# A change to a kernel

A Trainium2 kernel in raw Bass. Each change is traced through the code before it is run; then its result is given, and at the end why.

## The inputs

From the reference program:

~~~python
kernel_name = 'mk_flamingo_gated_d1_seqx_r8_5054a7'
~~~

The reference program's inputs, by name, type and shape:

~~~text
x: float32 [8, 128, 512]
ctx_4096: float32 [8, 128, 512]
mask_BxSxS2_bk0: bool [8, 128, 128]
g_xattn: float32 [1]
g_ffn: float32 [1]
L0_xattn_position_bias: float32 [32, 128, 128]
L0_xattn_ln_weight: float32 [512]
L0_xattn_w_q: float32 [4096, 512]
L0_xattn_w_k: float32 [4096, 512]
L0_xattn_w_v: float32 [4096, 512]
L0_xattn_w_out: float32 [512, 4096]
L0_ffn_router_w: float32 [512, 16]
L0_ffn_router_b: float32 [16]
L0_ffn_router_bias: float32 [16]
L0_ffn_ew1: float32 [16, 512, 128]
L0_ffn_eb1: float32 [16, 128]
L0_ffn_ew2: float32 [16, 512, 128]
L0_ffn_eb2: float32 [16, 128]
L0_ffn_ew3: float32 [16, 128, 512]
L0_ffn_eb3: float32 [16, 512]
L0_ffn_sw1: float32 [512, 256]
L0_ffn_sb1: float32 [256]
L0_ffn_sw2: float32 [512, 256]
L0_ffn_sb2: float32 [256]
L0_ffn_sw3: float32 [256, 512]
L0_ffn_sb3: float32 [512]
~~~

## The kernel

This version passes the check below. Parts that the changes do not touch are left out, as marked.

~~~python
from contextlib import ExitStack
import concourse.bass as bass
from concourse import mybir
F32 = mybir.dt.float32
F32R = mybir.dt.float32r
I32 = mybir.dt.int32
U8 = mybir.dt.uint8
ALU = mybir.AluOpType
ACT = mybir.ActivationFunctionType
AX = mybir.AxisListType
P = 128
B = 8
D = 512
C = D // P
T = B * P
H = 32
G = 4
NG = H // G
HALF = T // 2
BH = B // 2
E = 16
EG = 4
EM = E // EG
SH = 2
TOP = 2
NB = (TOP * T + E * (P - 1)) // P
NS = NB + 1
assert NS == H
POOL_ADDS = 7
GP = 32
W12 = 2 * C * P
EPS = 1e-5
BIG = 1e30
def need(eng, sem, count):
    if not isinstance(count, int) or count > 0:
        eng.wait_ge(sem, count)
def build(nc, x, ctxT, mask, gains, pbias, lnw, wqk, wv, wo, sw12, sw3, ew12, eb12, ew3, rw, rb, b3, out):
    with ExitStack() as stack:
        base = (nc.sbuf_base + 63) // 64 * 64
        top = [0]
        def place(name, shape, dtype, at=None):
            size = 1
            for n in shape[1:]:
                size *= n
            size = (size * (1 if dtype == U8 else 4) + 31) // 32 * 32
            if at is None:
                at, top[0] = top[0], top[0] + size
            return nc.alloc_sbuf_tensor_at(name, shape, dtype, offset=base + at)
        def room(size):
            at, top[0] = top[0], top[0] + size
            return at
        at_ctx_hi, at_ctx_lo = room(C * T * 4), room(C * T * 4)
        ctx_hi = place("ctx_hi", [P, C, T], F32R, at_ctx_hi)
        ctx_lo = place("ctx_lo", [P, C, T], F32R, at_ctx_lo)
        ctx_raw = place("ctx_raw", [P, C, T], F32, at_ctx_lo)
        at_wqk = room(4 * W12 * 4)
        wqk_hi = place("wqk_hi", [P, 2, 2, C, P], F32R, at_wqk)
        wqk_lo = place("wqk_lo", [P, 2, 2, C, P], F32R, at_wqk + 2 * W12 * 4)
        wqk_raw = place("wqk_raw", [P, 2, 2, C, P], F32, at_wqk + 2 * W12 * 4)
        at_wv = room(2 * C * D * 4)
        wv_hi = place("wv_hi", [P, C, D], F32R, at_wv)
        wv_lo = place("wv_lo", [P, C, D], F32R, at_wv + C * D * 4)
        wv_raw = place("wv_raw", [P, C, D], F32, at_wv + C * D * 4)
        at_xT = room(2 * C * T * 4)
        xT_hi = place("xT_hi", [P, C, T], F32R, at_xT)
        xT_lo = place("xT_lo", [P, C, T], F32R, at_xT + C * T * 4)
        acc = place("acc", [P, B, D], F32)
        at_wo = room(2 * G * D * 4)
        wo_hi = place("wo_hi", [P, G, D], F32R, at_wo)
        wo_lo = place("wo_lo", [P, G, D], F32R, at_wo + G * D * 4)
        wo_raw = place("wo_raw", [P, G, D], F32, at_wo + G * D * 4)
        at_v = room(B * G * P * 4)
        v_s = place("v_s", [P, B, G * P], F32, at_v)
        at_attn = room(2 * G * T * 4)
        attn_hi = place("attn_hi", [P, G, T], F32R, at_attn)
        attn_lo = place("attn_lo", [P, G, T], F32R, at_attn + G * T * 4)
        at_qk = room(2 * T * 4)
        qT = place("qT", [P, T], F32, at_qk)
        kT = place("kT", [P, T], F32, at_qk + T * 4)
        at_s = room(T * 4)
# ... lines 81 to 105 left out
        before = place("before", [P, P], F32)
# ... lines 107 to 140 left out
        def two(name, cols):
            at, cursor[0] = cursor[0], cursor[0] + 2 * cols * 4
            return [place(f"{name}{n}", [P, cols], F32, at + n * cols * 4) for n in range(2)]
# ... lines 144 to 148 left out
        assert cursor[0] <= at_attn + (2 * SH + 2) * T * 4
        y_pick = place("y_pick", [P, TOP, B, D], F32, at_ctx_hi)
        cursor = [at_wo]
        def small(name, shape, dtype=F32):
            size = 4
            for n in shape[1:]:
                size *= n
            at, cursor[0] = cursor[0], cursor[0] + (size + 31) // 32 * 32
            return place(name, shape, dtype, at)
# ... lines 158 to 173 left out
        gate_raw = small("gate_raw", [P, TOP, B])
        gate_f = small("gate_f", [P, TOP, B])
        block_no_i = small("block_no_i", [1, NS], I32)
        block_no = small("block_no", [1, NS])
# ... lines 178 to 185 left out
        def bank(name):
            return stack.enter_context(nc.psum_tensor(name, [P, D], F32))
# ... lines 188 to 193 left out
        ps_x = ps_turn + ps_score + ps_attn + ps_turn
        ps_x2 = ps_turn * (B // 2)
        ps_h1 = [ps_job[0], ps_attn[0]]
        ps_h2 = [ps_job[1], ps_attn[1]]
        x_slots = nc.dram_tensor("x_slots", (NS * P, D), F32, kind="Internal").ap()
        y_slots = nc.dram_tensor("y_slots", (NS * P, D), F32, kind="Internal").ap()
        x_slot_blocks = x_slots.rearrange("(b p) d -> b p d", p=P)
        y_slot_blocks = y_slots.rearrange("(b p) d -> b p d", p=P)
        def sem(name):
            return stack.enter_context(nc.semaphore(name))
# ... lines 204 to 245 left out
        xbT_psum, xbT_sbuf, hb_psum, hb_biased, silu_b_done, hb_gated, hbT_psum, hbT_sbuf, yb_psum, yb_sbuf = map(
            sem, ("xbT_psum", "xbT_sbuf", "hb_psum", "hb_biased", "silu_b_done", "hb_gated", "hbT_psum",
                  "hbT_sbuf", "yb_psum", "yb_sbuf"))
        gate_raw_ready, stores_known, gate_ready, y_scaled, first_added = map(
            sem, ("gate_raw_ready", "stores_known", "gate_ready", "y_scaled", "first_added"))
        b3_hi_done, b3_split, gates_hi_done = map(sem, ("b3_hi_done", "b3_split", "gates_hi_done"))
        final_ready, stored = sem("final_ready"), sem("stored")
        dve_chain = sem("dve_chain")
        block = stack.enter_context(nc.Block())
        def pair_loop(eng, step):
            step(0, 0, -1)
            step(1, 1, 0)
            step(2, 0, 0)
            with eng.Fori(1, NB // 2 - 2) as pair:
                step(2 * pair + 1, 1, pair)
                step(2 * pair + 2, 0, pair)
            for b in range(NB - 4, NB):
                step(b, b % 2, (b - 1) // 2)
        @block.sync
        def _(sp):
# ... lines 266 to 268 left out
            for t in range(B):
                sp.dma_start(acc[:, t], x[t]).then_inc(x_in[t], 16)
            sp.dma_start(wqk_raw[:, 0], wqk[0]).then_inc(wqk_in[0], 16)
            def load_step(g, j, first):
# ... lines 273 to 306 left out
            def load_x(b, k):
                sp.dma_start(xb[k][:], x_slot_blocks[b]).then_inc(xb_in[k], 16)
            def owner_of(b):
                return sp.value_load(owner[0:1, bass.ds(b, 1)], min_val=0, max_val=E - 1)
            def load_bias(e, k):
                sp.dma_start(bias_b[k][:], eb12[e].partition_broadcast(P)).then_inc(bias_b_in[k], 16)
            def store_y(b, k):
                sp.wait_ge(yb_sbuf, b + 1)
                sp.dma_start(y_slot_blocks[b], y_out[k][:]).then_inc(y_stored[k], 16)
            def block_step(b, k, pair):
                static = isinstance(b, int)
                if not (static and b + 1 >= NB):
                    e = owner_of(b + 1)
                    need(sp, hb_biased, b)
                    load_bias(e, 1 - k)
                if not (static and b + 4 >= NB):
                    sp.wait_ge(xbT_psum, b + 3)
                    load_x(b + 4, k)
                if not (static and b == 0):
                    store_y(b - 1, 1 - k)
            sp.wait_ge(h_psum, 4 * SH)
            def load_w3(n):
                some = slice(n * E // 4, (n + 1) * E // 4)
                sp.dma_start(w3_s[:, some], ew3[some].rearrange("e p d -> p e d")).then_inc(ew3_in, 16)
# ... lines 331 to 345 left out
            for t in range(B):
                sp.wait_ge(final_ready, t + 1)
                sp.dma_start(out[t], y_pick[:, 1, t]).then_inc(stored, 16)
            sp.wait_ge(stored, 16 * B)
        @block.gpsimd
        def _(pool):
# ... lines 352 to 363 left out
            def to_minus_half(dst, src, count):
                pool.wait_ge(var_ready, count)
                nc.gpsimd.tensor_tensor(dst, src, minus_half[:, 0:src.shape[1]], ALU.pow).then_inc(rstd_ready, 1)
            to_minus_half(rstd[:], rstd[:], 1)
            to_minus_half(rms[:], rms[:], 2)
            def bias_step(g, j, first):
                i = G * g + j
                if first and j == 0:
                    pool.wait_ge(mask_done, 1)
                pool.wait_ge(pos_in[j % 2], 16 * (2 * g + j // 2 + 1))
                need(pool, score_biased, 2 * i)
                nc.gpsimd.tensor_tensor(score_bias[:], mask_bias[:],
                                        pos_bias[:, j % 2].unsqueeze(1).broadcast_to([P, B, P]),
                                        ALU.add).then_inc(bias_ready, 1)
# ... lines 378 to 380 left out
                for j in range(G):
                    bias_step(g, j, False)
            for t in range(B):
                to_minus_half(rstd[:, t:t + 1], rstd[:, t:t + 1], 3 + t)
                pool.wait_ge(rstd_ready, 3 + t)
                nc.gpsimd.tensor_tensor(shift[:, t:t + 1], neg_mean[:, t:t + 1], rstd[:, t:t + 1],
                                        ALU.mult).then_inc(shift_ready, 1)
            pool.wait_ge(o_psum, B * NG)
            nc.gpsimd.iota(rank_i[:], pattern=[[0, B], [-1, E]], base=E, channel_multiplier=0).then_inc(rank_done, 1)
            nc.gpsimd.iota(block_no_i[:], pattern=[[1, NS]], base=0, channel_multiplier=0).then_inc(rank_done, 1)
            nc.gpsimd.memset(gates[:, 0:1, :], 1.0).then_inc(rank_done, 1)
            nc.gpsimd.memset(gates3[:], 0.0).then_inc(rank_done, 1)
            nc.gpsimd.iota(round_up_i[:], pattern=[[-1, 2]], base=1, channel_multiplier=0).then_inc(rank_done, 1)
            for n in range(2):
                nc.gpsimd.memset(scan[n][:, 0:E // 2], 0.0).then_inc(rank_done, 1)
            nc.gpsimd.memset(cum[:, 0, :], 0.0).then_inc(rank_done, 1)
            for padded in (masks_before, sums[0], sums[1]):
                nc.gpsimd.memset(padded[:, 0:B], 0.0).then_inc(rank_done, 1)
            pool.wait_ge(xn_ready, 2 * B)
            pool.wait_ge(cleared, 2 * 16 * NS)
            for n in range(TOP):
                pool.wait_ge(slots_ready, n + 1)
                for t in range(B):
                    nc.gpsimd.indirect_dma_start(
                        out=x_slots, out_offset=bass.IndirectOffsetOnAxis(ap=slot_i[n][:, t:t + 1], axis=0),
                        in_=x2n[:, t], in_offset=None, bounds_check=NB * P - 1, oob_is_err=False).then_inc(scattered, 16)
            pool.wait_ge(shared_added, B)
            pool.wait_ge(gate_raw_ready, 1)
            pool.wait_ge(stores_known, 1)
            stores = [pool.value_load(stores_i[0:1, k:k + 1], min_val=P, max_val=16 * NB) for k in range(2)]
            for k in range(2):
                pool.wait_ge(y_stored[k], stores[k])
            nc.gpsimd.tensor_tensor(gate_f[:].rearrange("p n t -> p (n t)"), gate_raw[:].rearrange("p n t -> p (n t)"),
                                    gain[:, 1:2].broadcast_to([P, TOP * B]), ALU.mult).then_inc(gate_ready, 1)
            def pick_up(t):
                for n in range(TOP):
                    nc.gpsimd.indirect_dma_start(
                        out=y_pick[:, n, t], out_offset=None, in_=y_slots,
                        in_offset=bass.IndirectOffsetOnAxis(ap=slot_i[n][:, t:t + 1], axis=0),
                        bounds_check=NB * P - 1, oob_is_err=False).then_inc(y_pick_in[t], 16)
            def add_first(t):
                pool.wait_ge(y_pick_in[t], 16 * TOP)
                nc.gpsimd.tensor_tensor(y_pick[:, 0, t], y_pick[:, 0, t], gate_f[:, 0, t:t + 1].broadcast_to([P, D]),
                                        ALU.mult).then_inc(y_scaled, 1)
                pool.wait_ge(y_scaled, t + 1)
                nc.gpsimd.tensor_tensor(acc[:, t], acc[:, t], y_pick[:, 0, t], ALU.add).then_inc(first_added, 1)
            pool.wait_ge(gate_ready, 1)
            for t in range(B):
                pick_up(t)
                if t >= 2:
                    add_first(t - 2)
            add_first(POOL_ADDS - 1)
        @block.tensor
        def _(pe):
            def three(psum, pairs, closed=True):
                n = len(pairs)
                for k, (l_hi, l_lo, r_hi, r_lo) in enumerate(pairs):
                    nc.tensor.matmul(psum, l_lo, r_hi, start=(k == 0), stop=False)
                    nc.tensor.matmul(psum, l_hi, r_lo, start=False, stop=False)
                    last = nc.tensor.matmul(psum, l_hi, r_hi, start=False, stop=(closed and k == n - 1))
                return last
            def cols(t, w=P):
                return slice(t * w, (t + 1) * w)
            def turn_tokens(src, t, psum):
                for c in range(C):
                    last = nc.tensor.transpose(psum[t][:, cols(c)], src[:, t, cols(c)], ident[:])
                last.then_inc(xT_psum, 1)
            def project_qk(g, j, which, half):
                hi, lo = (xT_hi, xT_lo) if which == 0 else (ctx_hi, ctx_lo)
                tok = cols(half, HALF)
                three(ps_job[half][:], [(wqk_hi[:, j % 2, which, c], wqk_lo[:, j % 2, which, c],
                                         hi[:, c, tok], lo[:, c, tok]) for c in range(C)]).then_inc(qk_psum, 1)
            def project_v(t):
                three(ps_job[t % 2][:], [(ctx_hi[:, c, cols(t)], ctx_lo[:, c, cols(t)], wv_hi[:, c], wv_lo[:, c])
                                         for c in range(C)]).then_inc(v_psum, 1)
            def project_out(t):
                three(ps_job[t % 2][:], [(attn_hi[:, s, cols(t)], attn_lo[:, s, cols(t)], wo_hi[:, s], wo_lo[:, s])
                                         for s in range(G)]).then_inc(o_psum, 1)
            def score(i):
                need(pe, qk_sbuf, 4 * i + 4)
                for half in range(2):
                    need(pe, score_biased, 2 * i - 1 + half)
                    for b in range(BH):
                        tok = cols(BH * half + b)
                        last = nc.tensor.matmul(ps_score[half][:, cols(b)], qT[:, tok], kT[:, tok], start=True, stop=True)
                    last.then_inc(score_psum, 1)
            def turn_probs(i):
                for half in range(2):
                    pe.wait_ge(probs_ready, 2 * i + 1 + half)
                    need(pe, pT_sbuf, 2 * i - 1 + half)
                    for b in range(BH):
                        last = nc.tensor.transpose(ps_turn[half][:, cols(b)], probs[:, half, b], ident[:])
                    last.then_inc(pT_psum, 1)
            def attend(i, slot):
                for half in range(2):
                    pe.wait_ge(pT_sbuf, 2 * i + 1 + half)
                    need(pe, attn_split, 2 * i - 1 + half)
                    for b in range(BH):
                        last = nc.tensor.matmul(ps_attn[half][:, cols(b)], v_s[:, BH * half + b, cols(slot)],
                                                pT[:, half, cols(b)], start=True, stop=True)
                    last.then_inc(attn_psum, 1)
            def head_step(g, j, first):
                i = G * g + j
# ... lines 484 to 486 left out
                if j == 1 and not first:
                    pe.wait_ge(wo_split, g)
                    pe.wait_ge(attn_split, 2 * G * g)
                    for t in range(B):
                        if t < 2:
                            pe.wait_ge(v_sbuf, B * g + B - 1 + t)
                        else:
                            pe.wait_ge(o_added, B * (g - 1) + t - 1)
                        project_out(t)
                pe.wait_ge(wqk_split, i + 1)
                for half in range(2):
                    if j == 1 and not first:
                        pe.wait_ge(o_added, B * (g - 1) + B - 1 + half)
                    elif first and j == 0:
                        pe.wait_ge(v_sbuf, 3 + half)
                    else:
                        pe.wait_ge(qk_sbuf, 4 * (i - 1) + 3 + half)
                    project_qk(g, j, 1, half)
# ... lines 505 to 523 left out
                if j == 0 and not first:
                    pe.wait_ge(wv_split, C + g)
                    for t in range(B):
                        if t < 2:
                            pe.wait_ge(qk_sbuf, 4 * i + 3 + t)
                        else:
                            pe.wait_ge(v_sbuf, B * g + t - 1)
                        project_v(t)
            def turn_when_free(t):
                pe.wait_ge(xn_ready, t + 1)
                if t < 6:
                    pe.wait_ge(v_sbuf, ps_first_v.index(ps_x[t]) + 1)
                else:
                    pe.wait_ge(xT_split, t - 5)
                turn_tokens(xn, t, ps_x)
# ... lines 539 to 556 left out
            def out_part(t, heads):
                for s in heads:
                    psum = ps_out[t % 4][:]
                    nc.tensor.matmul(psum, attn_lo[:, s, cols(t)], wo_hi[:, s], start=(s == 0), stop=False)
                    nc.tensor.matmul(psum, attn_hi[:, s, cols(t)], wo_lo[:, s], start=False, stop=False)
                    last = nc.tensor.matmul(psum, attn_hi[:, s, cols(t)], wo_hi[:, s], start=False, stop=(s == G - 1))
                if s == G - 1:
                    last.then_inc(o_psum, 1)
            def out_ahead(t):
                if t < 2:
                    pe.wait_ge(qk_sbuf, 4 * (H - 1) + 3 + t)
                else:
                    pe.wait_ge(score_biased, 2 * (H - 1) + t - 1)
                out_part(t, range(G - 1))
            def turn_x2(t):
                pe.wait_ge(xn_ready, B + t + 1)
                if t < 2:
                    pe.wait_ge(pT_sbuf, 2 * H)
                else:
                    pe.wait_ge(xT_split, B + t - 1)
                turn_tokens(x2n, t, ps_x2)
            score(H - 1)
            pe.wait_ge(wo_split, NG)
            pe.wait_ge(attn_split, 2 * (H - 1))
            out_ahead(0)
            out_ahead(1)
            turn_probs(H - 1)
            out_ahead(2)
            attend(H - 1, G - 1)
            out_ahead(3)
            for t in range(4):
                pe.wait_ge(attn_split, 2 * H)
                out_part(t, [G - 1])
            for t in range(4, B):
                pe.wait_ge(o_added, B * (NG - 1) + t - 3)
                out_part(t, range(G))
                if t == 4:
                    turn_x2(0)
                turn_x2(t - 3)
            def shared_h(n, which, half, chunks=range(C)):
                tok = cols(half, HALF)
                psum = (ps_h1, ps_h2)[which][half]
                if n:
                    pe.wait_ge((silu_done, h_gated)[which], half + 1)
                for c in chunks:
                    w_hi, w_lo = w12_hi[n][:, which, c], w12_lo[n][:, which, c]
                    nc.tensor.matmul(psum[:], w_lo, xT_hi[:, c, tok], start=(c == 0), stop=False)
                    nc.tensor.matmul(psum[:], w_hi, xT_lo[:, c, tok], start=False, stop=False)
                    last = nc.tensor.matmul(psum[:], w_hi, xT_hi[:, c, tok], start=False, stop=(c == C - 1))
                if C - 1 in chunks:
                    last.then_inc(h_psum, 1)
            pe.wait_ge(w12_split, 1)
            pe.wait_ge(xT_split, B + 4)
            pe.wait_ge(o_added, B * (NG - 1) + 6)
            shared_h(0, 0, 0)
            turn_x2(5)
            shared_h(0, 1, 0)
            turn_x2(6)
            pe.wait_ge(rw_split, 1)
            pe.wait_ge(o_added, B * NG)
            for half in range(2):
                pe.wait_ge(xT_split, B + BH * (half + 1))
                tok = cols(half, HALF)
                three(ps_score[half][0:E, :], [(rw_hi[:, c], rw_lo[:, c], xT_hi[:, c, tok], xT_lo[:, c, tok])
                                               for c in range(C)]).then_inc(logitsT_psum, 1)
                if half == 0:
                    turn_x2(7)
            def turn_logits(half):
                pe.wait_ge(logits_copied, half + 1)
                for t in range(BH * half, BH * (half + 1)):
                    last = nc.tensor.transpose(ps_turn[0][:, cols(t, E)], logitsT[:, cols(t)], ident[0:E, 0:E])
                last.then_inc(logits_psum, 1)
            turn_logits(0)
            shared_h(0, 0, 1, range(0, 1))
            turn_logits(1)
            shared_h(0, 0, 1, range(1, C))
            shared_h(0, 1, 1)
            pe.wait_ge(w12_split, 2)
            shared_h(1, 0, 0)
            shared_h(1, 1, 0)
            shared_h(1, 0, 1)
            shared_h(1, 1, 1)
            pe.wait_ge(const_done, 4)
            pe.wait_ge(counts_ready, 1)
            masks = rt[10]
            nc.tensor.matmul(ps_score[1][:, 0:B * E], before[:], masks[:].rearrange("p t e -> p (t e)"),
                             start=True, stop=False)
            nc.tensor.matmul(ps_score[1][:, 0:B * E], ones[:], cum[:, 0:B].rearrange("p t e -> p (t e)"),
                             start=False, stop=True)
            nc.tensor.matmul(ps_score[1][:, B * E:(B + 1) * E], ones[:], cum[:, B],
                             start=True, stop=True).then_inc(rank_psum, 1)
            pe.wait_ge(gates_done, 3)
            pe.wait_ge(logits_read, 1)
            for half in range(2):
                for b in range(BH):
                    last = nc.tensor.transpose((ps_score, ps_turn)[half][0][0:3 * GP, cols(b)],
                                               gates3[:, BH * half + b].rearrange("p n e -> p (n e)"), ident[:])
                last.then_inc(gT_psum, 1)
            for n in range(SH):
                pe.wait_ge(w3_split, n + 1)
            for t in range(B):
                if t % 4 == 0:
                    pe.wait_ge(h_split, 2 * (SH - 1) + t // 4 + 1)
                if t < 2:
                    pe.wait_ge((silu_done, h_gated)[t], 2 * SH - 1)
                else:
                    pe.wait_ge(shared_added, t - 1)
                three(ps_job[t % 2][:], [(hT_hi[n][:, cols(t)], hT_lo[n][:, cols(t)], w3_hi[n][:], w3_lo[n][:])
                                         for n in range(SH)], closed=False)
                if t == 0:
                    pe.wait_ge(gT_sbuf, 2)
                    pe.wait_ge(b3_split, 2)
                nc.tensor.matmul(ps_job[t % 2][:], gT[:, cols(t)], b3_s[:], start=False, stop=True)\
                  .then_inc(shared_psum, 1)
            def turn_x(b, k, loads):
                pe.wait_ge(xb_in[k], 16 * loads)
                need(pe, xbT_sbuf, b - 1)
                for c in range(C):
                    last = nc.tensor.transpose(ps_turn[k][:, cols(c)], xb[k][:, cols(c)], ident[:])
                last.then_inc(xbT_psum, 1)
            def turn_h(b, k):
                pe.wait_ge(hb_gated, b + 1)
                need(pe, hbT_sbuf, b - 1)
                nc.tensor.transpose(ps_score[k][:, 0:P], h_gate_b[k][:], ident[:]).then_inc(hbT_psum, 1)
            def owner_of(b):
                return pe.value_load(owner[0:1, bass.ds(b, 1)], min_val=0, max_val=E - 1)
            def block_y(b, k, e):
                pe.wait_ge(hbT_sbuf, b + 1)
                need(pe, yb_sbuf, b - 1)
                nc.tensor.matmul(ps_job[k][:], hT_b[k][:], w3_s[:, e], start=True, stop=True).then_inc(yb_psum, 1)
            def block_step(b, k, pair):
# ... lines 688 to 697 left out
                last.then_inc(hb_psum, 1)
                e_before = owner_of(b - 1) if not static and k == 1 else held[0]
                held[0] = e
                if not (static and b + 2 >= NB):
# ... lines 702 to 716 left out
        def _(act):
# ... lines 718 to 720 left out
            def copy(dst, src):
                return nc.scalar.activation(dst, src, ACT.Copy)
            def tokens_hi(t, n, psum):
                act.wait_ge(xT_psum, n + 1)
                copy(xT_hi[:, :, t * P:(t + 1) * P],
                     psum[t][:].rearrange("p (c k) -> p c k", c=C)).then_inc(xT_hi_done, 1)
            def exps(i, half):
                act.wait_ge(max_done, 2 * i + 1 + half)
                for b in range(BH):
                    last = nc.scalar.activation(probs[:, half, b], probs[:, half, b], ACT.Exp,
                                                bias=neg_max[:, half, b:b + 1],
                                                accum_out=row_sum[:, half, b:b + 1])
                last.then_inc(exp_done, 1)
            def take_qk(i, n, dst, half):
                act.wait_ge(qk_psum, 4 * i + n + 1)
                copy(dst[:, half * HALF:(half + 1) * HALF], ps_job[half][:]).then_inc(qk_sbuf, 1)
            def take_v(g, t):
                act.wait_ge(v_psum, B * g + t + 1)
                copy(v_s[:, t], ps_job[t % 2][:]).then_inc(v_sbuf, 1)
            def take_pT(i):
                for half in range(2):
                    act.wait_ge(pT_psum, 2 * i + 1 + half)
                    copy(pT[:, half], ps_turn[half][:]).then_inc(pT_sbuf, 1)
            def take_attn_hi(i, slot):
                for half in range(2):
                    act.wait_ge(attn_psum, 2 * i + 1 + half)
                    copy(attn_hi[:, slot, half * HALF:(half + 1) * HALF], ps_attn[half][:]).then_inc(attn_hi_done, 1)
            def scaled(dst, src, scale, shift):
                return nc.scalar.activation(dst, src, ACT.Identity, bias=shift, scale=scale)
# ... lines 750 to 755 left out
            def take_first_v(t):
                act.wait_ge(v_psum, t + 1)
                copy(v_s[:, t], ps_first_v[t][:]).then_inc(v_sbuf, 1)
            for t in range(B):
                scaled(xn[:, t], acc[:, t], rms_scale[:, t:t + 1], rms_shift[:, t:t + 1]).then_inc(x_normed, 1)
                if t >= 1:
                    take_first_v(t - 1)
            take_first_v(B - 1)
            def head_step(g, j, first):
# ... lines 765 to 769 left out
                if before:
                    exps(i - 1, 1)
                else:
                    for t in range(3):
                        tokens_hi(t, t, ps_x)
# ... lines 775 to 787 left out
            for j in range(G):
                head_step(0, j, True)
                for t in (2 * j, 2 * j + 1):
                    scaled(acc[:, t], acc[:, t], rstd[:, t:t + 1], shift[:, t:t + 1]).then_inc(ln_ready, 1)
            with act.Fori(1, NG) as g:
                for j in range(G):
# ... lines 794 to 798 left out
            def split_w12(n):
                act.wait_ge(w12_in[n], 16)
                copy(w12_hi[n][:].rearrange("p w c k -> p (w c k)"), w12_raw[n][:, 0:W12]).then_inc(w12_hi_done, 1)
            def split_w3(n):
                act.wait_ge(w3_in[n], 16)
                copy(w3_hi[n][:], w3_raw[n][:]).then_inc(w3_hi_done, 1)
            def normalise_x2(t):
                act.wait_ge(shift_ready, t + 1)
                scaled(x2n[:, t], acc[:, t], rstd[:, t:t + 1], shift[:, t:t + 1]).then_inc(xn_ready, 1)
            for t in range(B):
                normalise_x2(t)
                if t >= 1:
                    tokens_hi(t - 1, B + t - 1, ps_x2)
                if t in (1, 3):
                    split_w12(t // 2)
                if t in (4, 5):
                    split_w3(t - 4)
            tokens_hi(B - 1, 2 * B - 1, ps_x2)
            for half in range(2):
                act.wait_ge(logitsT_psum, half + 1)
# ... lines 819 to 831 left out
            def take_xbT(b, k):
                act.wait_ge(xbT_psum, b + 1)
                copy(xbT[k][:], ps_turn[k][:]).then_inc(xbT_sbuf, 1)
            def take_y(b, k, stores):
                act.wait_ge(yb_psum, b + 1)
                need(act, y_stored[k], 16 * stores)
                copy(y_out[k][:], ps_job[k][:]).then_inc(yb_sbuf, 1)
            def block_step(b, k, pair):
                static = isinstance(b, int)
                act.wait_ge(hb_biased, b + 1)
                nc.scalar.activation(silu_b[k][:], h_b[k][:, 0:P], ACT.Silu).then_inc(silu_b_done, 1)
                if not (static and b + 2 >= NB):
                    take_xbT(b + 2, k)
                if not (static and b == 0):
                    take_y(b - 1, 1 - k, pair)
# ... lines 847 to 851 left out
        def _(dve):
            V = nc.vector
            links = [0]
            def chain(ins):
                links[0] += 1
                ins.then_inc(dve_chain, 1)
                dve.wait_ge(dve_chain, links[0])
            def split(hi, lo, raw, in_sem, in_count, hi_sem, done_sem, count):
                dve.wait_ge(in_sem, in_count)
                V.tensor_copy(hi, raw).then_inc(hi_sem, 1)
                dve.wait_ge(hi_sem, count)
                V.tensor_tensor(lo, raw, hi, ALU.subtract).then_inc(done_sem, 1)
            def tokens_lo(t, n, psum):
                dve.wait_ge(xT_hi_done, n + 1)
                tok = slice(t * P, (t + 1) * P)
                V.tensor_tensor(xT_lo[:, :, tok], psum[t][:].rearrange("p (c k) -> p c k", c=C),
                                xT_hi[:, :, tok], ALU.subtract).then_inc(xT_split, 1)
# ... lines 869 to 875 left out
            for t in range(B):
                dve.wait_ge(x_in[t], 16)
                last = V.bn_stats(stats[:, t], acc[:, t])
            chain(last)
            for t in range(B):
# ... lines 881 to 884 left out
            V.scalar_tensor_tensor(out=shift[:], in0=mean_var[:, :, 0], scalar=-1.0, in1=rstd[:],
                                   op0=ALU.mult, op1=ALU.mult)
            chain(V.tensor_tensor(rms[:], mean_var[:, :, 1], rstd[:], ALU.mult))
            chain(V.tensor_tensor(rms[:], rms[:], rstd[:], ALU.mult))
            V.tensor_scalar(rms[:], rms[:], EPS, None, ALU.add).then_inc(var_ready, 1)
            dve.wait_ge(rstd_ready, 2)
            V.tensor_tensor(rms_shift[:], shift[:], rms[:], ALU.mult)
            V.tensor_tensor(rms_scale[:], rstd[:], rms[:], ALU.mult).then_inc(rms_ready, 1)
            split(wqk_hi[:, 0], wqk_lo[:, 0], wqk_raw[:, 0], wqk_in[0], 16, wqk_hi_done, wqk_split, 1)
            dve.wait_ge(lnw_in, 16)
            for t in range(B):
                dve.wait_ge(x_normed, t + 1)
                V.tensor_tensor(xn[:, t], xn[:, t], lnw_s[:], ALU.mult).then_inc(xn_ready, 1)
            dve.wait_ge(mask_in, 16)
            V.tensor_scalar(mask_bias[:], mask_u8[:], -1.0, BIG, ALU.add, ALU.mult).then_inc(mask_done, 1)
            dve.wait_ge(mask_done, 1)
            chain(V.tensor_reduce(any_mask[:], mask_bias[:], AX.X, ALU.max))
            chain(V.tensor_scalar(any_mask[:], any_mask[:], -1.0, None, ALU.is_ge))
            for t in range(B):
                tokens_lo(t, t, ps_x)
            dve.wait_ge(rw_in, 16)
            chain(V.tensor_copy(rw_hi[:], rw_raw[:]))
            V.tensor_tensor(rw_lo[:], rw_raw[:], rw_hi[:], ALU.subtract).then_inc(rw_split, 1)
            def bias_and_max(i):
                dve.wait_ge(bias_ready, i + 1)
                for half in range(2):
                    dve.wait_ge(score_psum, 2 * i + 1 + half)
                    V.tensor_tensor(probs[:, half], ps_score[half][:].rearrange("p (b k) -> p b k", b=BH),
                                    score_bias[:, BH * half:BH * (half + 1)], ALU.add).then_inc(score_biased, 1)
                for half in range(2):
                    dve.wait_ge(score_biased, 2 * i + 1 + half)
                    V.tensor_reduce(neg_max[:, half], probs[:, half], AX.X, ALU.max, negate=True).then_inc(max_done, 1)
            def normalise(i, count):
                for half in range(2):
                    dve.wait_ge(exp_done, 2 * i + 1 + half)
                    V.reciprocal(row_inv[:, half], row_sum[:, half]).then_inc(count, 1)
                    dve.wait_ge(count, 4 * i + 2 * half + 1)
                    V.tensor_tensor(row_scale[:, half], row_inv[:, half], any_mask[:, BH * half:BH * (half + 1)],
                                    ALU.mult).then_inc(count, 1)
                    dve.wait_ge(count, 4 * i + 2 * half + 2)
                    V.tensor_tensor(probs[:, half], probs[:, half],
                                    row_scale[:, half].unsqueeze(2).broadcast_to([P, BH, P]),
                                    ALU.mult).then_inc(probs_ready, 1)
            def take_attn_lo(i, slot):
                for half in range(2):
                    dve.wait_ge(attn_hi_done, 2 * i + 1 + half)
                    tok = slice(half * HALF, (half + 1) * HALF)
                    V.tensor_tensor(attn_lo[:, slot, tok], ps_attn[half][:], attn_hi[:, slot, tok],
                                    ALU.subtract).then_inc(attn_split, 1)
            def add_out(g, t):
                dve.wait_ge(o_psum, B * g + t + 1)
                return V.tensor_tensor(acc[:, t], ps_job[t % 2][:], acc[:, t], ALU.add)
            def head_step(g, j, first):
                i = G * g + j
                before = not (first and j == 0)
                if before:
                    bias_and_max(i - 1)
                if j == 0 and not first:
                    split(wv_hi[:], wv_lo[:], wv_raw[:], wv_in, 16 * g, wv_hi_done, wv_split, C + g)
                if j == 1 and not first:
                    for t in range(B):
                        add_out(g - 1, t).then_inc(o_added, 1)
                n = (j + 1) % 2
                if before:
                    normalise(i - 1, row_scaled)
                split(wqk_hi[:, n], wqk_lo[:, n], wqk_raw[:, n], wqk_in[n], 16 * (2 * g + (j + 1) // 2 + 1),
                      wqk_hi_done, wqk_split, i + 2)
                if j == 3:
                    split(wo_hi[:], wo_lo[:], wo_raw[:], wo_in, 16 * (g + 1), wo_hi_done, wo_split, g + 1)
                if before:
                    take_attn_lo(i - 1, (j - 1) % G)
            for j in range(G):
                head_step(0, j, True)
            dve.wait_ge(ln_ready, B)
            with dve.Fori(1, NG) as g:
                for j in range(G):
                    head_step(g, j, False)
            def add_residual(t):
                V.scalar_tensor_tensor(out=acc[:, t], in0=acc[:, t], scalar=gain[:, 0:1], in1=x_res[:, t],
                                       op0=ALU.mult, op1=ALU.add).then_inc(residual_added, 1)
            bias_and_max(H - 1)
            dve.wait_ge(gain_done, 1)
            dve.wait_ge(x_res_in, 16)
            dve.wait_ge(o_added, B * (NG - 1))
            for t in range(2):
                add_residual(t)
            normalise(H - 1, row_scaled)
            for t in range(2, B):
                add_residual(t)
            take_attn_lo(H - 1, G - 1)
            def w12_lo_part(buf, count):
                dve.wait_ge(w12_hi_done, count)
                V.tensor_tensor(w12_lo[buf][:].rearrange("p w c k -> p (w c k)"), w12_raw[buf][:, 0:W12],
                                w12_hi[buf][:].rearrange("p w c k -> p (w c k)"), ALU.subtract).then_inc(w12_split, 1)
            def w3_lo_part(buf, count):
                dve.wait_ge(w3_hi_done, count)
                V.tensor_tensor(w3_lo[buf][:], w3_raw[buf][:], w3_hi[buf][:], ALU.subtract).then_inc(w3_split, 1)
            for t in range(B):
                dve.wait_ge(o_psum, B * (NG - 1) + t + 1)
                dve.wait_ge(residual_added, t + 1)
                V.scalar_tensor_tensor(out=acc[:, t], in0=ps_out[t % 4][:], scalar=gain[:, 0:1], in1=acc[:, t],
                                       op0=ALU.mult, op1=ALU.add).then_inc(o_added, 1)
                dve.wait_ge(o_added, B * (NG - 1) + t + 1)
                chain(V.bn_stats(stats[:, t], acc[:, t]))
                chain(V.bn_aggr(mean_var[:, t], stats[:, t]))
                V.tensor_scalar(neg_mean[:, t:t + 1], mean_var[:, t, 0:1], -1.0, None, ALU.mult)
                V.tensor_scalar(rstd[:, t:t + 1], mean_var[:, t, 1:2], EPS, None, ALU.add).then_inc(var_ready, 1)
                if t >= 3:
                    tokens_lo(t - 3, B + t - 3, ps_x2)
                if t in (3, 5):
                    w12_lo_part(t // 4, t // 4 + 1)
            for t in range(B - 3, B):
                tokens_lo(t, B + t, ps_x2)
            for n in range(SH):
                w3_lo_part(n, n + 1)
            def gate_h(n, half):
                dve.wait_ge(h_psum, 4 * n + 2 * half + 2)
                need(dve, h_split, 2 * (n - 1) + half + 1 if n else 0)
                dve.wait_ge(silu_done, 2 * n + half + 1)
                V.scalar_tensor_tensor(out=hT[:, half], in0=ps_h2[half][:], scalar=w12_raw[n][:, W12 + 1:W12 + 2],
                                       in1=silu[:, half], op0=ALU.add, op1=ALU.mult).then_inc(h_gated, 1)
            def h_lo(n, half):
                dve.wait_ge(h_hi_done, 2 * n + half + 1)
                tok = slice(half * HALF, (half + 1) * HALF)
                V.tensor_tensor(hT_lo[n][:, tok], hT[:, half], hT_hi[n][:, tok], ALU.subtract).then_inc(h_split, 1)
            def along(a, n):
                return a.unsqueeze(2).broadcast_to([P, B, n])
            def pick_first(src, rank, tiles, ones, n):
                chain(V.tensor_reduce(ones[0][:], src[:], AX.X, ALU.max))
                chain(V.tensor_tensor(tiles[0][:], src[:], along(ones[0][:], n), ALU.is_equal))
                chain(V.tensor_tensor(tiles[1][:], tiles[0][:], rank, ALU.mult))
                chain(V.tensor_reduce(ones[1][:], tiles[1][:], AX.X, ALU.max))
                chain(V.tensor_tensor(tiles[2][:], tiles[1][:], along(ones[1][:], n), ALU.is_equal))
                return tiles[2]
            def pick_two(src, less, rank, tiles, ones, n):
                one = pick_first(src, rank, tiles[0:3], ones[0:2], n)
                chain(V.scalar_tensor_tensor(out=less[:], in0=one[:], scalar=-BIG, in1=src[:],
                                             op0=ALU.mult, op1=ALU.add))
                two = pick_first(less, rank, tiles[3:6], ones[2:4], n)
                return one, two
            dve.wait_ge(b3_in, 16)
            V.tensor_copy(b3_s[:], b3_raw[:]).then_inc(b3_hi_done, 1)
            dve.wait_ge(b3_hi_done, 1)
            V.tensor_tensor(b3_s[2 * GP:], b3_raw[2 * GP:], b3_s[2 * GP:], ALU.subtract).then_inc(b3_split, 2)
            logits, shifted = rt[0], rt[1]
            dve.wait_ge(logits_psum, 2)
            dve.wait_ge(rb_in, 16)
            V.tensor_tensor(logits[:], ps_turn[0][:, 0:B * E].rearrange("p (t e) -> p t e", t=B),
                            rb_s[:, 0].unsqueeze(1).broadcast_to([P, B, E]), ALU.add).then_inc(logits_read, 1)
            dve.wait_ge(logits_read, 1)
            chain(V.tensor_reduce(r1[0][:], logits[:], AX.X, ALU.max))
            V.tensor_tensor(shifted[:], logits[:], along(r1[0][:], E), ALU.subtract).then_inc(router_in, 1)
            dve.wait_ge(rank_done, 11)
            rank = rt[2]
            V.tensor_copy(block_no[:], block_no_i[:])
            V.tensor_copy(round_up[:], round_up_i[:])
            chain(V.tensor_copy(rank[:], rank_i[:]))
            dve.wait_ge(router_exp, 1)
            chain(V.tensor_reduce(r1[1][:], shifted[:], AX.X, ALU.add))
            chain(V.reciprocal(r1[2][:], r1[1][:]))
            chain(V.tensor_tensor(shifted[:], shifted[:], along(r1[2][:], E), ALU.mult))
            scores = rt[0]
            chain(V.tensor_tensor(scores[:], shifted[:], rb_s[:, 1].unsqueeze(1).broadcast_to([P, B, E]), ALU.add))
            gate_h(0, 0)
            chain(V.tensor_reduce(rg[0][:], scores[:].rearrange("p t (g m) -> p t g m", g=EG), AX.X, ALU.max))
            one, two = pick_two(rg[0], rg[1], rank[:, :, 0:EG], rg[2:8], r1[3:7], EG)
            gate_h(0, 1)
            chain(V.tensor_tensor(rg[8][:], one[:], two[:], ALU.add))
            chain(V.tensor_scalar(rg[9][:], rg[8][:], -1.0, BIG, ALU.add, ALU.mult))
            kept = rt[1]
            chain(V.tensor_tensor(kept[:].rearrange("p t (g m) -> p (t g) m", g=EG),
# ... lines 1056 to 1064 left out
            V.tensor_tensor(cum[:, 1:], sums[1][:, B:], sums[1][:, B - 4:2 * B - 4], ALU.add).then_inc(counts_ready, 1)
            chain(V.tensor_tensor(gates[:, 1:1 + E, :].rearrange("p e t -> p t e"), masks[:], scores[:], ALU.mult))
            V.tensor_copy(gates_hi[:], gates[:]).then_inc(gates_hi_done, 1)
            dve.wait_ge(gates_hi_done, 1)
# ... lines 1069 to 1080 left out
            src, dst = scan
            for d in (1, 2, 4, 8):
                chain(V.tensor_tensor(dst[:, E // 2:], src[:, E // 2:], src[:, E // 2 - d:E // 2 + E - d], ALU.add))
                src, dst = dst, src
            end = src[:, E // 2:]
            chain(V.tensor_tensor(first_slot[:], end, nblocks[:], ALU.subtract))
            slots = rt[2]
            chain(V.scalar_tensor_tensor(
                out=slots[:], in0=first_slot[:].unsqueeze(1).broadcast_to([P, B, E]), scalar=float(P),
                in1=ps_score[1][:, 0:B * E].rearrange("p (t e) -> p t e", t=B), op0=ALU.mult, op1=ALU.add))
            for n in range(TOP):
                chain(V.tensor_tensor(rt[9][:], picked[n][:], slots[:], ALU.mult))
                chain(V.tensor_reduce(slot_f[n][:], rt[9][:], AX.X, ALU.add))
                V.tensor_copy(slot_i[n][:], slot_f[n][:]).then_inc(slots_ready, 1)
            gate_h(1, 0)
            h_lo(1, 0)
            chain(V.tensor_tensor(ended[:], block_no[:].unsqueeze(2).broadcast_to([1, NS, E]),
                                  end[0:1].unsqueeze(1).broadcast_to([1, NS, E]), ALU.is_ge))
            chain(V.tensor_reduce(owner_f[:], ended[:], AX.X, ALU.add))
            V.tensor_scalar(owner[:], owner_f[:], float(E - 1), None, ALU.min).then_inc(owner_ready, 1)
            gate_h(1, 1)
            h_lo(1, 1)
            chain(V.tensor_tensor(stores_i[:], round_up[:], end[0:1, E - 1:E].broadcast_to([1, 2]), ALU.add))
            chain(V.tensor_scalar(stores_i[:], stores_i[:], 1, None, ALU.arith_shift_right))
            V.tensor_scalar(stores_i[:], stores_i[:], 4, None, ALU.logical_shift_left).then_inc(stores_known, 1)
            for n in range(TOP):
                chain(V.tensor_tensor(rt[9][:], picked[n][:], scores[:], ALU.mult))
                last = V.tensor_reduce(gate_raw[:, n], rt[9][:], AX.X, ALU.add)
                if n == 0:
                    chain(last)
            last.then_inc(gate_raw_ready, 1)
            for t in range(B):
                dve.wait_ge(shared_psum, t + 1)
                V.scalar_tensor_tensor(out=acc[:, t], in0=ps_job[t % 2][:], scalar=gain[:, 1:2], in1=acc[:, t],
                                       op0=ALU.mult, op1=ALU.add).then_inc(shared_added, 1)
            def take_hT(b, k):
                dve.wait_ge(hbT_psum, b + 1)
                V.tensor_copy(hT_b[k][:], ps_score[k][:, 0:P]).then_inc(hbT_sbuf, 1)
            def block_step(b, k, pair):
                if not (isinstance(b, int) and b == 0):
                    take_hT(b - 1, 1 - k)
                dve.wait_ge(hb_psum, b + 1)
                dve.wait_ge(bias_b_in[k], 16 * (pair + 2 - k))
                V.tensor_tensor(h_b[k][:], ps_attn[k][:, 0:2 * P], bias_b[k][:], ALU.add).then_inc(hb_biased, 1)
                dve.wait_ge(silu_b_done, b + 1)
                V.tensor_tensor(h_gate_b[k][:], silu_b[k][:], h_b[k][:, P:2 * P], ALU.mult).then_inc(hb_gated, 1)
            pair_loop(dve, block_step)
            take_hT(NB - 1, 0)
            dve.wait_ge(gate_ready, 1)
            for t in range(B):
                dve.wait_ge(y_pick_in[t], 16 * TOP)
                if t < POOL_ADDS:
                    dve.wait_ge(first_added, t + 1)
                else:
                    chain(V.scalar_tensor_tensor(out=acc[:, t], in0=y_pick[:, 0, t], scalar=gate_f[:, 0, t:t + 1],
                                                 in1=acc[:, t], op0=ALU.mult, op1=ALU.add))
                V.scalar_tensor_tensor(out=y_pick[:, 1, t], in0=y_pick[:, 1, t], scalar=gate_f[:, 1, t:t + 1],
                                       in1=acc[:, t], op0=ALU.mult, op1=ALU.add).then_inc(final_ready, 1)
def kernel(x, ctx_4096, mask_BxSxS2_bk0, g_xattn, g_ffn, L0_xattn_position_bias, L0_xattn_ln_weight,
           L0_xattn_w_q, L0_xattn_w_k, L0_xattn_w_v, L0_xattn_w_out, L0_ffn_router_w, L0_ffn_router_b,
           L0_ffn_router_bias, L0_ffn_ew1, L0_ffn_eb1, L0_ffn_ew2, L0_ffn_eb2, L0_ffn_ew3, L0_ffn_eb3,
           L0_ffn_sw1, L0_ffn_sb1, L0_ffn_sw2, L0_ffn_sb2, L0_ffn_sw3, L0_ffn_sb3):
    import numpy as np
    import concourse.bacc as bacc
    from concourse.bass_utils import run_bass_kernel_spmd as run
    def chunks(wT, width):
        return wT.reshape(C, P, -1, width).transpose(2, 1, 0, 3)
    wq = chunks(np.asarray(L0_xattn_w_q).T, P)
    wk = chunks(np.asarray(L0_xattn_w_k).T, P)
    wqk = np.stack([wq, wk], axis=2)
    wqk = np.concatenate([wqk, wqk[:1]])
    wv = chunks(np.asarray(L0_xattn_w_v).T, G * P)
    wo = np.asarray(L0_xattn_w_out).T.reshape(NG, G, P, D).transpose(0, 2, 1, 3)
    sw12 = np.concatenate([chunks(np.asarray(L0_ffn_sw1), P).reshape(SH, P, C * P),
                           chunks(np.asarray(L0_ffn_sw2), P).reshape(SH, P, C * P),
                           np.asarray(L0_ffn_sb1).reshape(SH, P, 1), np.asarray(L0_ffn_sb2).reshape(SH, P, 1)], axis=2)
    ew12 = np.concatenate([np.asarray(L0_ffn_ew1).reshape(E, C, P, P), np.asarray(L0_ffn_ew2).reshape(E, C, P, P)],
                          axis=3).transpose(0, 2, 1, 3)
    b3 = np.concatenate([np.asarray(L0_ffn_sb3)[None], np.asarray(L0_ffn_eb3)])
    b3_three = np.zeros((3, GP, D), b3.dtype)
    b3_three[:, :E + 1] = b3
    arrays = {
        "x": np.asarray(x),
        "ctxT": np.asarray(ctx_4096).reshape(T, C, P).transpose(2, 1, 0),
        "mask": np.asarray(mask_BxSxS2_bk0),
        "gains": np.concatenate([np.asarray(g_xattn), np.asarray(g_ffn)]),
        "pbias": np.asarray(L0_xattn_position_bias),
        "lnw": np.asarray(L0_xattn_ln_weight),
        "wqk": wqk,
        "wv": wv,
        "wo": wo,
        "sw12": sw12,
        "sw3": np.asarray(L0_ffn_sw3).reshape(SH, P, D),
        "ew12": ew12,
        "eb12": np.concatenate([np.asarray(L0_ffn_eb1), np.asarray(L0_ffn_eb2)], axis=1),
        "ew3": np.asarray(L0_ffn_ew3),
        "rw": np.asarray(L0_ffn_router_w).reshape(C, P, E).transpose(1, 0, 2),
        "rb": np.stack([np.asarray(L0_ffn_router_b), np.asarray(L0_ffn_router_bias)]),
        "b3": b3_three.reshape(3 * GP, D),
    }
    nc = bacc.Bacc("TRN2", target_bir_lowering=False, num_devices=1)
    args = []
    for name in arrays:
        a = arrays[name] = np.ascontiguousarray(arrays[name])
        args.append(nc.dram_tensor(f"{name}_dram", a.shape, mybir.dt.from_np(a.dtype), kind="ExternalInput").ap())
    out = nc.dram_tensor("out_dram", (B, P, D), F32, kind="ExternalOutput").ap()
    build(nc, *args, out)
    result = run(nc, [{f"{name}_dram": a for name, a in arrays.items()}], core_ids=[0])
    return result.results[0]["out_dram"]
~~~

## The check

Each version is built for the chip and then run in the instruction-level simulator with its race detector on. The run must end, and the outputs must be finite and agree with the reference within bounds. A version can fail by a data race, a semaphore race, a deadlock, NaN or inf, wrong values, a read of memory that it has not written, or a refusal by the build. The simulator fills memory that was never written with NaN and refuses most reads of bytes that still belong to an earlier tile. The race detector takes semaphore waits and drains, with what follows from them, as order. Queue order serves between TensorE's matmuls and transposes, except in the row-tile case below; on another engine it does not order a compute instruction's write after an earlier compute instruction's read, whatever the distance. It also counts as data races, when nothing orders them, two engines on one PSUM bank and 32-partition quadrant, reads included; two matmuls from different row tiles of one tiling mode into one bank and quadrant; and two Pool instructions in which different Q7 cores both read or both write the same 16 partitions, the cores being counted from each operand's start partition. A wait on an engine's compute instruction covers its earlier compute instructions. Most reads of SBUF or PSUM bytes last written under another tensor's name are refused, padding included.

## Change 1, to the kernel above

~~~diff
--- before.py
+++ after.py
@@ -26,7 +26,7 @@
 NB = (TOP * T + E * (P - 1)) // P
 NS = NB + 1
 assert NS == H
-POOL_ADDS = 7
+POOL_ADDS = 8
 GP = 32
 W12 = 2 * C * P
 EPS = 1e-5
@@ -610,8 +610,9 @@
             pe.wait_ge(o_added, B * (NG - 1) + 6)
             shared_h(0, 0, 0)
             turn_x2(5)
+            turn_x2(6)
             shared_h(0, 1, 0)
-            turn_x2(6)
+            turn_x2(7)
             pe.wait_ge(rw_split, 1)
             pe.wait_ge(o_added, B * NG)
             for half in range(2):
@@ -619,8 +620,6 @@
                 tok = cols(half, HALF)
                 three(ps_score[half][0:E, :], [(rw_hi[:, c], rw_lo[:, c], xT_hi[:, c, tok], xT_lo[:, c, tok])
                                                for c in range(C)]).then_inc(logitsT_psum, 1)
-                if half == 0:
-                    turn_x2(7)
             def turn_logits(half):
                 pe.wait_ge(logits_copied, half + 1)
                 for t in range(BH * half, BH * (half + 1)):
@@ -989,12 +988,13 @@
                 chain(V.bn_aggr(mean_var[:, t], stats[:, t]))
                 V.tensor_scalar(neg_mean[:, t:t + 1], mean_var[:, t, 0:1], -1.0, None, ALU.mult)
                 V.tensor_scalar(rstd[:, t:t + 1], mean_var[:, t, 1:2], EPS, None, ALU.add).then_inc(var_ready, 1)
-                if t >= 3:
-                    tokens_lo(t - 3, B + t - 3, ps_x2)
-                if t in (3, 5):
-                    w12_lo_part(t // 4, t // 4 + 1)
+                if t == 3:
+                    w12_lo_part(0, 1)
+                for n in {3: [0], 4: [1], 5: [2, 3], 7: [4]}.get(t, []):
+                    tokens_lo(n, B + n, ps_x2)
             for t in range(B - 3, B):
                 tokens_lo(t, B + t, ps_x2)
+            w12_lo_part(1, 2)
             for n in range(SH):
                 w3_lo_part(n, n + 1)
             def gate_h(n, half):
~~~

### Trace

1. The hunks, in order.
- Hunk 1: `POOL_ADDS` goes from 7 to 8. Its printed uses are `add_first(POOL_ADDS - 1)` on Pool and `if t < POOL_ADDS:` on DVE. Touched: `y_scaled`, `first_added`, `y_pick[:, 0, t]`, `acc[:, t]`.
- Hunks 2 and 3: on PE, `turn_x2(6)` moves before `shared_h(0, 1, 0)`, and `turn_x2(7)` moves before the logits matmuls. Touched: `ps_turn`, `xn_ready`, `xT_split`, `xT_psum`.
- Hunk 4: on DVE, `tokens_lo` for x2 is regrouped, `w12_lo_part(0, 1)` goes ahead of `tokens_lo(0)`, and `w12_lo_part(1, 2)` goes after the last `tokens_lo`. Touched: `xT_lo`, `xT_split`, `w12_lo`, `w12_split`.

2. Hunk 4, trips. Old: t=3 gives tokens 0, t=4 gives 1, t=5 gives 2, t=6 gives 3, t=7 gives 4, then 5, 6, 7. New: t=3 gives 0, t=4 gives 1, t=5 gives 2 and 3, t=6 nothing, t=7 gives 4, then `range(B - 3, B)` gives 5, 6, 7. Each index occurs once and in order, so `xT_split` at B+n+1 still means token n is done. The meaning of the counts is kept.

3. Can DVE at t=5 wait on tokens 3 for ever? `tokens_lo(3, 11, ...)` waits `xT_hi_done` 12, which needs ACT `tokens_hi(3)`. ACT issues that after `normalise_x2(4)`, which needs `shift_ready` 5, and DVE raised `var_ready` for t=4 in its previous trip. `tokens_hi(3)` also needs `xT_psum` 12, which is PE `turn_x2(3)` in the PE trip t=6. That trip waits `o_added` +3, met by DVE t=2. `turn_x2(3)` waits `xn_ready` B+4 and `xT_split` B+2; the latter is tokens 1, done in DVE t=4. PE reaches trip 6 after trip 5, whose `turn_x2(2)` needs `xT_split` B+1, from DVE t=3. No cycle closes here.

4. DVE t=7 waits `o_psum` for out 7. PE trip 7 waits `o_added` +4 and runs `out_part(7, ...)` before `turn_x2(4)`, which needs `xT_split` B+3, tokens 2. All come from DVE trips no later than 5. Then `tokens_lo(4)` follows ACT `tokens_hi(4)`, which follows `normalise_x2(5)`. This progresses.

5. `w12_lo_part(0, 1)` before `tokens_lo(0)`: is some ordering lost? It waits `w12_hi_done` 1. ACT increments that in `split_w12(0)` at t=1, after `tokens_hi(0, B, ps_x2)` on the same queue. A wait on an engine's compute instruction covers its earlier compute instructions, so the PE turn that `tokens_hi(0)` waited for is still ordered before the write to `w12_lo[0]`. PE is not blocked for ever by it either: trip 5's `turn_x2(2)` does wait behind it through `xT_split` B+1, but `w12_hi_done` 1 comes from ACT at t=1, which of PE's turns needs `turn_x2(0)` in trip 4, and `w12_split` 1 is first waited on after trip 7.

6. `w12_lo_part(1, 2)` now runs after tokens 7. PE waits `w12_split` 2 only after `turn_logits(1)` and `shared_h(0, 1, 1)`. DVE needs for tokens 5, 6, 7 only `turn_x2(5..7)`, which PE issues before that wait. The later write loses no earlier order, and the count still goes 1 then 2.

7. Hunks 2 and 3, PE. After trip 7 PE waits `w12_split` 1, `xT_split` B+4 (tokens 3, done in DVE t=5) and `o_added` +6 (DVE t=5). `turn_x2(5)` waits `xT_split` B+4, `turn_x2(6)` waits B+5 (tokens 4, DVE t=7), `turn_x2(7)` waits B+6 (tokens 5, which needs `turn_x2(5)`, already issued). `xn_ready` B+7 and B+8 come from ACT after DVE t=6 and t=7. There is no circular wait.

8. Bank reuse in `ps_turn`: `ps_x2` alternates the two banks, so `turn_x2(6)` overwrites the bank of tokens 4, and its wait B+5 says tokens 4 were read by DVE, which itself followed the ACT copy. `turn_x2(7)` against tokens 5 has B+6. `shared_h(0, 1, 0)` writes `ps_job[1]` and the logits write `ps_score`, neither a `ps_turn` bank. `turn_logits(0)` writes `ps_turn[0]`, after the half=1 wait `xT_split` B+8, which covers tokens 6. The bank order holds. The Trainium skill's PSUM page makes any two engines on one bank and quadrant collide, and these waits keep them apart.

9. Hunk 1, Pool. The loop is
`for t in range(B): pick_up(t)` with `if t >= 2: add_first(t - 2)`.
With B=8: t=2 runs `add_first(0)`, t=5 runs `add_first(3)`, t=7 runs `add_first(5)`. So the loop runs indices 0 to 5. Then one single call `add_first(POOL_ADDS - 1)` follows: previously `add_first(6)`, now `add_first(7)`. Does anything run index 6? No printed line does; Pool's program ends there.

10. Follow the counts. Each `add_first(t)` first waits `y_pick_in[t]` 32, scales with `.then_inc(y_scaled, 1)`, then does `pool.wait_ge(y_scaled, t + 1)`. After indices 0 to 5, `y_scaled` is 6 and `first_added` is 6. In `add_first(7)` the multiply raises `y_scaled` to 7, then Pool waits `y_scaled` >= 8. The only increment of `y_scaled` is that multiply, and Pool itself is the engine now stopped, so the value stays 7. Pool never issues its last add.

11. DVE side: `if t < POOL_ADDS: dve.wait_ge(first_added, t + 1)` now covers all t. Trips 0 to 5 pass with counts 1 to 6. Trip t=6 waits `first_added` >= 7, and the count is 6. DVE stops, `final_ready` stays 6, and SP stops at `sp.wait_ge(final_ready, t + 1)` with t=6. Even if Pool's wait had passed, token 6 would never have been scaled and added.

12. Could a data race come before it? Pool's multiply on `y_pick[:, 0, 7]` follows `y_pick_in[7]` at 32, and DVE no longer touches that slice. Earlier `acc[:, t]` adds stay ordered by `shared_added` B and `first_added`. Nothing new there is unordered.

13. Lines partly left out (`block_step`, `head_step`, the ACT tail) are unchanged and do not bear on this count. The regrouping of turns and splits holds up in all its waits. The certain fault is the skipped `add_first(6)`: Pool waits for `y_scaled` 8 with 7 increments available, on every schedule. The forecast is a hang at the end of the kernel.

Verdict before the run: it deadlocks (chance of passing: 2 in 100).

### Result

The version deadlocked.

~~~text
DeadlockException: Deadlock detected!
simulate(): machine quiescent with 7 timeline(s) still parked — deadlock:
  The program has branches, so an instruction said to be still to come may never run.
  Core 0: PL is stuck at I-875 (TensorTensor, kernel.py:426): y_scaled (Sem228) is 7 and must be >= 8. Everything found on this core that adds to it has run; PL I-873 (TensorTensor, kernel.py:423) is the last in program order.
  Core 0: SP is stuck at I-600 (DMACopy, kernel.py:348): final_ready (Sem233) is 6 and must be >= 7. DVE I-4454 (TensorScalarPtr, kernel.py:1137) would add 1, but DVE is stuck at it; 1 more instruction would add to it.
  Core 0: DVE is stuck at I-4454 (TensorScalarPtr, kernel.py:1137): first_added (Sem229) is 6 and must be >= 7. PL I-875 (TensorTensor, kernel.py:426) would add 1, but PL is stuck at it.
  Core 0: ACT is stuck at I-4464 (EventSemaphore, just after kernel.py:721): barrier_Pool_Activation_PE_DVE_SP_release (Sem97) is 0 and must be >= 1. PL I-4473 (EventSemaphore) would add 4, but comes 4 instructions after I-875, where PL is stuck.
  Core 0: PE is stuck at I-4466 (EventSemaphore, just after kernel.py:685): barrier_Pool_Activation_PE_DVE_SP_release (Sem97) is 0 and must be >= 1. PL I-4473 (EventSemaphore) would add 4, but comes 4 instructions after I-875, where PL is stuck.
~~~

## Trying a fix

Steps 9 to 11 found this fault. I-875 is the `y_scaled` wait of `add_first(7)`, at 7 of 8, because `add_first(6)` is never issued; DVE's `first_added` 6 of 7 and SP's `final_ready` 6 of 7 follow. The repair must issue index 6 before 7.

~~~diff
--- before.py
+++ after.py
@@ -430,5 +430,6 @@
                 if t >= 2:
                     add_first(t - 2)
-            add_first(POOL_ADDS - 1)
+            for t in range(B - 2, POOL_ADDS):
+                add_first(t)
         @block.tensor
         def _(pe):
~~~

The pickup loop runs indices 0 to 5 and the tail now runs 6 and 7, so `y_scaled` and `first_added` both reach 8 in order, and DVE and SP can finish. The two pickups are already issued, so `y_pick_in[6]` reaches 32. The new add on `acc[:, 6]` follows `shared_added` B and precedes DVE's read through `first_added` 7. A race report held back until the end is the remaining small risk. Chance of passing: 93 in 100.

The patched version passed the check.

The run confirms the repair: the check passes with eight Pool adds, so `y_scaled` and `first_added` are raised for every token. The patch cures the fault, adds no extra order, and gives up no part of the change; the patched version was not run on a chip. No hunk was tested alone. The pickup loop still adds tokens 0 to 5 whatever `POOL_ADDS` is, so a value below 6 would need that loop bounded too.

## Why change 1 failed

The deciding rule comes from the code: a count that no remaining instruction can raise is never met. In the passing kernel `POOL_ADDS` was 7, so the lone call after the loop was `add_first(6)`, and DVE added token 7 itself in its `else` branch. A chip would hang too (not run), since the Trainium skill's page on debugging hangs lists unsatisfiable semaphore waits as a cause.

The trace in hindsight. Steps 9 and 10 decided it, and step 11 carried the stop over to DVE and SP as the message then showed. The regrouped turns and splits of steps 2 to 8 stand unchanged in the patched version, which passed; that settles those doubts for the simulator. The trace named no second fault in the failing version, and the run of the patched version showed none. Step 13 sets the left-out lines aside, and the deadlock's cause does not rest on them.

To carry over. When a constant that sets how many indices a software-pipelined loop and its tail must cover changes, list the indices that the loop and its tail call really run, and compare the number of semaphore increments with every `t + 1` wait. A one-call tail covers one leftover index, not two.
